# Moving the bias products from the setup block into the projection phase, and interleaving the key-weight chunks with the first key projections

A Trainium2 kernel in raw Bass, reviewed for correctness before it was run.

## The reference

~~~python
import numpy as np
import jax
import jax.numpy as jnp
def _softmax(x, axis=-1):
    return jax.nn.softmax(x, axis=axis)
def _gelu(x):
    return jax.nn.gelu(x, approximate=True)
def _silu(x):
    return jax.nn.silu(x)
def _sigmoid(x):
    return jax.nn.sigmoid(x)
def _layernorm(x, axis=-1, eps=1e-05):
    m = jnp.mean(x, axis=axis, keepdims=True)
    v = jnp.var(x, axis=axis, keepdims=True)
    return (x - m) / jnp.sqrt(v + eps)
def _scatter_add(tgt, idx, src, axis=0):
    return tgt.at[idx].add(src)
def _segment_sum(src, seg, n):
    return jax.ops.segment_sum(src, seg, n)
kernel_name = 'mk_flamingo_gated_d1_seqx_r4_c9df8a'
def setup_inputs(seed: int=0):
    np.random.seed(seed)
    _w = jnp.asarray
    def _rec_inputs():
        import jax
        import jax.numpy as jnp
        _rk = jax.random.key(seed)
        x = 7.22e-05 + 1 * jax.random.normal(jax.random.fold_in(_rk, 1), (16, 128, 1024), jnp.float32)
        _lenS = 128 - jax.random.randint(jax.random.fold_in(_rk, 7), (16,), 0, max(1, 128 // 4) + 1, jnp.int32)
        _lenS2 = 128 - jax.random.randint(jax.random.fold_in(_rk, 8), (16,), 0, max(1, 128 // 4) + 1, jnp.int32)
        _ctx_4096P = jax.random.normal(jax.random.fold_in(_rk, 11), (16, 16, 1024), jnp.float32)
        _ctx_4096c = jax.random.dirichlet(jax.random.fold_in(_rk, 511), 0.3 * jnp.ones((16,), jnp.float32), (16, 128))
        _ctx_4096t = jnp.einsum('bsk,bkd->bsd', _ctx_4096c, _ctx_4096P)
        _ctx_4096t = _ctx_4096t * jax.lax.rsqrt(jnp.mean(jnp.square(_ctx_4096t)) + 1e-12) * 0.953939
        ctx_4096 = 4.13588e-05 + 0.999923 * (_ctx_4096t + 0.3 * jax.random.normal(jax.random.fold_in(_rk, 611), (16, 128, 1024), jnp.float32))
        _g = jax.random.normal(jax.random.fold_in(_rk, 9001), (2, 1), jnp.float32)
        _g = jnp.sign(_g) * jnp.maximum(jnp.abs(_g), 1.0) + (_g == 0) * 1.0
        g_xattn = _g[0]
        g_ffn = _g[1]
        return (x, ctx_4096, g_xattn, g_ffn)
    x, ctx_4096, g_xattn, g_ffn = _rec_inputs()
    def _L0_xattn_setup():
        import jax, jax.numpy as jnp
        import numpy as np
        import math
        D_MODEL = 256
        NHEAD = 16
        MAX_SUP = 4
        DK = D_MODEL // NHEAD
        DM = D_MODEL * MAX_SUP
        B, S = (2, 256)
        key = jax.random.key(seed)
        ks = jax.random.split(key, 12)
        std = 0.02
        inp = {'q': jax.random.normal(ks[0], (B, S, DM), jnp.float32), 'k': jax.random.normal(ks[1], (B, S, DM), jnp.float32), 'v': jax.random.normal(ks[2], (B, S, DM), jnp.float32), 'Wq': jax.random.normal(ks[3], (DM, DM), jnp.float32) * std, 'bq': jnp.zeros((DM,), jnp.float32), 'Wk': jax.random.normal(ks[4], (DM, DM), jnp.float32) * std, 'bk': jnp.zeros((DM,), jnp.float32), 'Wv': jax.random.normal(ks[5], (DM, DM), jnp.float32) * std, 'bv': jnp.zeros((DM,), jnp.float32), 'interference': jax.random.normal(ks[6], (NHEAD, MAX_SUP, MAX_SUP), jnp.float32), 'amp': jnp.ones((1,), jnp.float32), 'Wo': jax.random.normal(ks[7], (DM, DM), jnp.float32) * std, 'bo': jnp.zeros((DM,), jnp.float32)}
        return inp
    _L0_xattn_all = _L0_xattn_setup()
    _L0_xattn_in = {k: v for k, v in _L0_xattn_all.items() if k in ('Wq', 'bq', 'Wk', 'bk', 'Wv', 'bv', 'interference', 'amp', 'Wo', 'bo')}
    del _L0_xattn_all
    def _L0_ffn_setup():
        import jax, jax.numpy as jnp
        import numpy as np
        import math
        B, S, IN, OUT = (4, 512, 1024, 1024)
        E, R, K = (8, 64, 128)
        SCALE = 64.0 / 64.0
        MULTIPLIER = 1.0
        key = jax.random.key(seed)
        ks = jax.random.split(key, 6)
        return {'x': jax.random.normal(ks[0], (B, S, IN), jnp.float32), 'W_org': jax.random.normal(ks[1], (OUT, IN), jnp.float32) * 0.02, 'lora_down': jax.random.normal(ks[2], (E, IN, R), jnp.float32) * 0.02, 'lora_up': jax.random.normal(ks[3], (E, R, OUT), jnp.float32) * 0.02, 'lora_keys': jax.random.normal(ks[4], (E, K), jnp.float32), 'Wq': jax.random.normal(ks[5], (K, IN), jnp.float32) * 0.02}
    _L0_ffn_all = _L0_ffn_setup()
    _L0_ffn_in = {k: v for k, v in _L0_ffn_all.items() if k in ('W_org', 'lora_down', 'lora_up', 'lora_keys', 'Wq')}
    del _L0_ffn_all
    return {'x': x, 'ctx_4096': ctx_4096, 'g_xattn': g_xattn, 'g_ffn': g_ffn, 'L0_xattn_Wq': _L0_xattn_in['Wq'], 'L0_xattn_bq': _L0_xattn_in['bq'], 'L0_xattn_Wk': _L0_xattn_in['Wk'], 'L0_xattn_bk': _L0_xattn_in['bk'], 'L0_xattn_Wv': _L0_xattn_in['Wv'], 'L0_xattn_bv': _L0_xattn_in['bv'], 'L0_xattn_interference': _L0_xattn_in['interference'], 'L0_xattn_amp': _L0_xattn_in['amp'], 'L0_xattn_Wo': _L0_xattn_in['Wo'], 'L0_xattn_bo': _L0_xattn_in['bo'], 'L0_ffn_W_org': _L0_ffn_in['W_org'], 'L0_ffn_lora_down': _L0_ffn_in['lora_down'], 'L0_ffn_lora_up': _L0_ffn_in['lora_up'], 'L0_ffn_lora_keys': _L0_ffn_in['lora_keys'], 'L0_ffn_Wq': _L0_ffn_in['Wq']}
def reference(x, ctx_4096, g_xattn, g_ffn, L0_xattn_Wq, L0_xattn_bq, L0_xattn_Wk, L0_xattn_bk, L0_xattn_Wv, L0_xattn_bv, L0_xattn_interference, L0_xattn_amp, L0_xattn_Wo, L0_xattn_bo, L0_ffn_W_org, L0_ffn_lora_down, L0_ffn_lora_up, L0_ffn_lora_keys, L0_ffn_Wq):
    import jax
    import jax.numpy as jnp
    def _L0_xattn_ref(q, k, v, Wq, bq, Wk, bk, Wv, bv, interference, amp, Wo, bo):
        import jax, jax.numpy as jnp
        import numpy as np
        import math
        D_MODEL = 256
        NHEAD = 16
        MAX_SUP = 4
        DK = D_MODEL // NHEAD
        DM = D_MODEL * MAX_SUP
        B, S = (2, 256)
        b, s, dm = q.shape
        H, M = (interference.shape[0], interference.shape[1])
        dk = dm // (H * M)
        def proj(x, W, bias):
            y = x @ W.T + bias
            y = y.reshape(b, s, H, dk, M)
            return jnp.transpose(y, (0, 2, 1, 3, 4))
        qh = proj(q, Wq, bq)
        kh = proj(k, Wk, bk)
        vh = proj(v, Wv, bv)
        def interfere(x):
            return x + 0.1 * amp[0] * jnp.einsum('bhsdi,hij->bhsdj', x, interference)
        qh, kh, vh = (interfere(qh), interfere(kh), interfere(vh))
        scores = jnp.einsum('bhqdm,bhkdm->bhqkm', qh, kh) / math.sqrt(dk)
        weights = jax.nn.softmax(scores, axis=3)
        out = jnp.einsum('bhqkm,bhkdm->bhqdm', weights, vh)
        out = jnp.transpose(out, (0, 2, 1, 3, 4)).reshape(b, s, dm)
        return out @ Wo.T + bo
    def _L0_ffn_ref(x, W_org, lora_down, lora_up, lora_keys, Wq):
        import jax, jax.numpy as jnp
        import numpy as np
        import math
        B, S, IN, OUT = (4, 512, 1024, 1024)
        E, R, K = (8, 64, 128)
        SCALE = 64.0 / 64.0
        MULTIPLIER = 1.0
        base = jnp.einsum('bsi,oi->bso', x, W_org)
        q = jnp.einsum('bi,ki->bk', x.mean(axis=1), Wq)
        scores = jnp.einsum('bk,ek->be', q, lora_keys) / math.sqrt(K)
        coeffs = jax.nn.softmax(scores, axis=-1)
        h = jnp.einsum('bsi,eir->bser', x, lora_down)
        delta = jnp.einsum('be,bser,ero->bso', coeffs, h, lora_up)
        return base + delta * (SCALE * MULTIPLIER)
    x = x + jnp.tanh(g_xattn[0]) * _L0_xattn_ref(_layernorm(x, axis=-1), ctx_4096, ctx_4096, L0_xattn_Wq, L0_xattn_bq, L0_xattn_Wk, L0_xattn_bk, L0_xattn_Wv, L0_xattn_bv, L0_xattn_interference, L0_xattn_amp, L0_xattn_Wo, L0_xattn_bo)
    x = x + jnp.tanh(g_ffn[0]) * _L0_ffn_ref(_layernorm(x, axis=-1), L0_ffn_W_org, L0_ffn_lora_down, L0_ffn_lora_up, L0_ffn_lora_keys, L0_ffn_Wq)
    return x
_drawn_inputs = setup_inputs
def setup_inputs(seed=0):
    import zlib
    import numpy as np
    out = dict(_drawn_inputs(seed))
    spreads = {'L0_xattn_bq': (0.0, 0.8),
     'L0_xattn_bk': (0.0, 0.8),
     'L0_xattn_bv': (0.0, 0.1),
     'L0_xattn_bo': (0.0, 0.1)}
    factors = {'L0_ffn_lora_keys': 8.0, 'L0_ffn_Wq': 8.0}
    for name, (base, spread) in spreads.items():
        noise = np.random.default_rng([zlib.crc32(name.encode()), seed]).standard_normal(out[name].shape)
        drawn = base * np.exp(spread * noise) if base else spread * noise
        out[name] = jnp.asarray(drawn.astype(out[name].dtype))
    for name, factor in factors.items():
        out[name] = (out[name] * factor).astype(out[name].dtype)
    return out
~~~

## The kernel before

This version passed the check below.

Parts that the change does not touch are left out, as marked.

~~~python
from contextlib import ExitStack
import concourse.bass as bass
from concourse import mybir
F32 = mybir.dt.float32
F32R = mybir.dt.float32r
ALU = mybir.AluOpType
ACT = mybir.ActivationFunctionType
AX = mybir.AxisListType
P = 128
EPS = 1e-5
class Job:
    def __init__(self, pe, dve, act=None, reads=0, pe_wait=None, act_wait=None, dve_wait=None,
                 act_pre=None, dve_pre=None):
        self.pe, self.dve, self.act, self.reads = pe, dve, act, reads
        self.pe_wait, self.act_wait, self.dve_wait = pe_wait, act_wait, dve_wait
        self.act_pre, self.dve_pre = act_pre, dve_pre
class Line:
    def __init__(self, banks, filled, scaled, emptied):
        self.banks, self.jobs = banks, []
        self.filled, self.scaled, self.emptied = filled, scaled, emptied
    def add(self, job):
        self.jobs.append(job)
        return len(self.jobs)
    def bank(self, n):
        return self.banks[n % len(self.banks)]
    def wait_filled(self, eng, end):
        eng.wait_ge(self.filled, sum(1 for job in self.jobs[:end] if job.pe))
    def run_tensor(self, pe):
        ring = len(self.banks)
        for n, job in enumerate(self.jobs):
            need = max(n + 1 - ring, job.reads, 0)
            if job.pe:
                if need:
# ... lines 34 to 37 left out
    def run_scalar(self, act):
        for n, job in enumerate(self.jobs):
            if job.act_pre:
                job.act_pre(act)
# ... lines 42 to 47 left out
    def run_vector(self, dve):
        scaled = 0
        for n, job in enumerate(self.jobs):
            if job.dve_pre:
                job.dve_pre(dve)
            if job.act:
                scaled += 1
# ... lines 55 to 60 left out
def build(nc, x, ctx_in, g_xattn, g_ffn, wq, bq, wk, bk, wv, bv, interference, amp, wo, bo,
          w_org, lora_down, lora_up, lora_keys, w_key, out):
    NB, S, D = x.shape
    NH, NM, _ = interference.shape
    DK = D // (NH * NM)
    HM = NH * NM
    NE, _, R = lora_down.shape
    NK = w_key.shape[0]
    T = NB * S
    KC = D // P
    GB = 4
    NG = NB // GB
    GT = GB * S
    HALF = 512
    LC = NE * R // P
    STACK = 3 * DK
    OCT = P // DK
    NOCT = HM // OCT
    PAIRS = HM // 2
# ... lines 80 to 83 left out
    k_stack = nc.dram_tensor("k_stack", (HM, 3, DK, T), F32, kind="Internal").ap()
    q_stack = nc.dram_tensor("q_stack", (HM, 3, DK, T), F32, kind="Internal").ap()
    v_pad = nc.dram_tensor("v_pad", (T, PAIRS * 2 * 32), F32, kind="Internal").ap()
    x_mid = nc.dram_tensor("x_mid", (T, D), F32, kind="Internal").ap()
    top = ExitStack()
    with top:
        def sem(name):
            return top.enter_context(nc.semaphore(name))
        def sb(name, shape, dt=F32, stack=top):
            return stack.enter_context(nc.sbuf_tensor(name, shape, dt))
        def arriving(name, rows, before=0):
            with ExitStack() as overlaid:
                if before:
                    sb(f"{name}_before", [P, before], stack=overlaid)
                tile = sb(name, [P, rows, D], stack=overlaid)
            return [tile[:, j, :] for j in range(rows)]
        banks = [top.enter_context(nc.psum_tensor(f"bank{i}", [P, HALF], F32)) for i in range(8)]
# ... lines 101 to 103 left out
        s_chain = sem("s_chain")
        chain = [0]
        def link(ins):
            chain[0] += 1
            ins.then_inc(s_chain, 1)
            nc.vector.wait_ge(s_chain, chain[0])
        def split_hi(hi, bank_ap, **kw):
            return nc.scalar.activation(hi, bank_ap, ACT.Copy, **kw)
        def split_lo(lo, bank_ap, hi):
            return nc.vector.tensor_tensor(lo, bank_ap, hi.bitcast(F32), ALU.subtract)
        def three_products(bank_ap, station, moving, chunks):
            last = None
            for i, k in enumerate(chunks):
                (sh, sl), (mh, ml) = station(k), moving(k)
                nc.tensor.matmul(bank_ap, sh, mh, start=(i == 0), stop=False)
                nc.tensor.matmul(bank_ap, sh, ml, start=False, stop=False)
                last = nc.tensor.matmul(bank_ap, sl, mh, start=False, stop=(i == len(chunks) - 1))
            return last
        place_a, place_b, place_c = (sb(f"place_{n}", [P, KC, D], F32R) for n in "abc")
        def half_place(place, i, width):
            part = place[:, i * KC // 2:(i + 1) * KC // 2, :]
            return part.rearrange("p a (b c) -> p (a b) c", c=width)
        proj = ExitStack()
        w0_hi, w0_lo = (sb(n, [P, KC, D], F32R, proj) for n in ("w0_hi", "w0_lo"))
        mix = sb("mix", [P, KC, P], stack=proj)
        bias_mixed = sb("bias_mixed", [P, 2, KC], stack=proj)
        bv_row = sb("bv_row", [P, D], stack=proj)
        NRAW = 3
        raw = [sb(f"raw{i}", [P, D], F32, proj) for i in range(NRAW)]
        tin = [sb(f"tin{i}", [P, D], F32, proj) for i in range(2)]
        s_raw = [sem(f"s_raw{i}") for i in range(NRAW)]
        s_tin = [sem(f"s_tin{i}") for i in range(2)]
        with ExitStack() as st, nc.Block() as block:
            jm = sb("jm", [NM, NH, NM], stack=st)
            amp4 = sb("amp4", [NM, 1], stack=st)
            braw = sb("braw", [3 * KC, P], stack=st)
            graw = sb("graw", [P, 2], stack=st)
            rowsel = sb("rowsel", [NM, P // NM, NM], stack=st)
            jrow = sb("jrow", [P, NH, NM], stack=st)
            group = sb("group", [P, P // NM], stack=st)
            bcol = sb("bcol", [P, 3 * KC], stack=st)
            bvb = sb("bvb", [P, KC, P], stack=st)
            s_in, s_id, s_ready, s_mm, s_g = (sem(n) for n in ("s_in", "s_id", "s_ready", "s_mm", "s_g"))
            @block.sync
            def _(sp):
                sp.dma_start(raw[0][:], wk[0:P, :]).then_inc(s_raw[0], 16)
                with nc.allow_non_contiguous_dma(reason="a few hundred small elements"):
                    sp.dma_start(jm[:], interference.rearrange("h i j -> i h j")).then_inc(s_in, 16)
                    sp.dma_start(amp4[:], amp.partition_broadcast(NM)).then_inc(s_in, 16)
                    sp.dma_start(graw[:, 0:1], g_xattn.partition_broadcast(P)).then_inc(s_in, 16)
                    sp.dma_start(graw[:, 1:2], g_ffn.partition_broadcast(P)).then_inc(s_in, 16)
                    for i, b in enumerate((bk, bq, bv)):
                        sp.dma_start(braw[i * KC:(i + 1) * KC, :],
                                     b.rearrange("(c i) -> c i", i=P)).then_inc(s_in, 16)
                for i in range(1, NRAW):
                    sp.dma_start(raw[i][:], wk[i * P:(i + 1) * P, :]).then_inc(s_raw[i], 16)
                for i in range(2):
                    sp.dma_start(tin[i][:], ctx_t[i * P:(i + 1) * P, :]).then_inc(s_tin[i], 16)
            @block.gpsimd
            def _(pool):
                pool.memset(ident[:], 0.0).then_inc(s_id, 1)
                pool.wait_ge(s_id, 1)
                pool.affine_select(out=ident[:], in_=ident[:], compare_op=ALU.not_equal, fill=1.0, base=0,
                                   pattern=[[-1, P]], channel_multiplier=1).then_inc(s_id, 1)
            @block.scalar
            def _(act):
                act.wait_ge(s_in, 7 * 16)
                act.activation(gates[:], graw[:], ACT.Tanh).then_inc(s_g, 1)
            @block.vector
            def _(dve):
                dve.wait_ge(s_in, 7 * 16)
                dve.wait_ge(s_id, 2)
                dve.tensor_copy(rowsel[:], ident[0:NM, 0:NM].unsqueeze(1).to_broadcast([NM, P // NM, NM]))
                dve.tensor_reduce(group[:], ident[:].rearrange("p (g f) -> p g f", f=NM), AX.X, ALU.add)
                link(dve.tensor_scalar(jm[:], jm[:], amp4[:, 0:1], 0.1, ALU.mult, ALU.mult))
                link(dve.tensor_tensor(jm[:], jm[:],
                                       ident[0:NM, 0:NM].unsqueeze(1).to_broadcast([NM, NH, NM]), ALU.add))
                dve.sem_inc(s_ready, 1)
                dve.wait_ge(s_mm, 2)
                dve.tensor_copy(jrow[:].rearrange("p h m -> p (h m)"), banks[0][:, 0:HM])
                link(dve.tensor_copy(bcol[:], banks[1][:, 0:3 * KC]))
                for c in range(KC):
                    for h2 in range(2):
                        width = P // 2
                        dst = mix[:, c, h2 * width:(h2 + 1) * width].rearrange("p (m d) -> p m d", m=NM)
                        dve.tensor_tensor(
                            dst, jrow[:, 2 * c + h2, :].unsqueeze(2).to_broadcast([P, NM, DK]),
                            group[:, h2 * DK:(h2 + 1) * DK].unsqueeze(1).to_broadcast([P, NM, DK]), ALU.mult)
                link(dve.tensor_copy(bvb[:], bcol[:, 2 * KC:3 * KC].unsqueeze(2).to_broadcast([P, KC, P])))
                dve.sem_inc(s_ready, 1)
                dve.wait_ge(s_mm, 3)
                dve.tensor_copy(bias_mixed[:, 0, :], banks[2][:, 0:KC])
                dve.tensor_scalar(bias_mixed[:, 1, :], banks[2][:, KC:2 * KC], DK ** -0.5, None, ALU.mult)
                dve.tensor_copy(bv_row[:, 0:HALF], banks[3][:])
                link(dve.tensor_copy(bv_row[:, HALF:D], banks[4][:]))
            @block.tensor
            def _(pe):
                pe.wait_ge(s_ready, 1)
                pe.wait_ge(s_in, 7 * 16)
                pe.matmul(banks[0][:, 0:HM], rowsel[:].rearrange("m g f -> m (g f)"),
                          jm[:].rearrange("i h j -> i (h j)"), start=True, stop=True).then_inc(s_mm, 1)
                pe.transpose(banks[1][:, 0:3 * KC], braw[:], ident[0:3 * KC, 0:3 * KC]).then_inc(s_mm, 1)
                pe.wait_ge(s_ready, 2)
                for a in range(2):
                    for c in range(KC):
                        pe.matmul(banks[2][:, a * KC + c:a * KC + c + 1], mix[:, c, :],
                                  bcol[:, a * KC + c:a * KC + c + 1], start=True, stop=True)
                for c in range(KC):
                    last = pe.matmul(banks[3 + c // 4][:, (c % 4) * P:(c % 4 + 1) * P], bvb[:, c, :],
                                     mix[:, c, :], start=True, stop=True)
                last.then_inc(s_mm, 1)
        class RawRing:
            def __init__(self, line, plan, tiles, sems, preloaded=0):
                self.line, self.plan, self.tiles, self.sems = line, plan, tiles, sems
                self.uses, self.last, self.preloaded = 0, {}, preloaded
            def take(self, src, ahead=0.5):
                slot, n = self.uses % len(self.tiles), self.uses // len(self.tiles) + 1
                free = self.last.get(slot, 0)
                def load(sp):
                    if free:
                        sp.wait_ge(self.line.emptied, free)
                    dst = self.tiles[slot][0:src.shape[0], 0:src.shape[-1]]
                    sp.dma_start(dst, src).then_inc(self.sems[slot], 16)
                if self.uses >= self.preloaded:
                    self.plan.append((free - ahead, load))
                self.uses += 1
                return slot, lambda eng: eng.wait_ge(self.sems[slot], 16 * n)
            def release(self, slot, end):
                self.last[slot] = end
        def weight_chunk(line, ring, w, c, w_hi, w_lo, mixed=None, reorder=None, reads=0):
            slot, landed = ring.take(w[c * P:(c + 1) * P, :])
            def reorder_inputs(act):
                tiles, done, ends = reorder
                landed(act)
                if c >= len(tiles):
                    line.wait_filled(act, ends[c - len(tiles)])
                act.activation(tiles[c % len(tiles)].rearrange("p (h m d) -> p h m d", h=NH, m=NM),
                               ring.tiles[slot][:].rearrange("p (h d m) -> p h m d", h=NH, m=NM), ACT.Copy).then_inc(done, 1)
            for half in range(2):
                def pe_fn(bank, half=half):
                    src = reorder[0][c % len(reorder[0])] if reorder else ring.tiles[slot]
                    for q in range(4):
                        rows = src[:, (4 * half + q) * P:(4 * half + q + 1) * P]
                        dst = bank[:, q * P:(q + 1) * P]
                        if mixed is not None:
                            last = nc.tensor.matmul(dst, rows, mixed[:, c, :], start=True, stop=True)
                        else:
                            last = nc.tensor.transpose(dst, rows, ident[:])
                    return last
                hi = w_hi[:, 4 * half:4 * half + 4, c * P:(c + 1) * P]
                lo = w_lo[:, 4 * half:4 * half + 4, c * P:(c + 1) * P]
                end = line.add(Job(
                    pe_fn, lambda bank, hi=hi, lo=lo: split_lo(lo, bank[:].rearrange("p (q r) -> p q r", q=4), hi),
                    act=lambda bank, hi=hi: split_hi(hi, bank[:].rearrange("p (q r) -> p q r", q=4)),
                    pe_wait=(lambda pe: pe.wait_ge(reorder[1], c + 1)) if reorder else landed, reads=reads))
            ring.release(slot, end)
            if reorder:
                reorder[2][c] = end
            return end, reorder_inputs
        def transpose_jobs(line, tile, wait, hi, lo, sums=None):
            for half in range(2):
                def pe_fn(bank, half=half):
                    for q in range(4):
                        k = 4 * half + q
                        last = nc.tensor.transpose(bank[:, q * P:(q + 1) * P], tile[:, k * P:(k + 1) * P], ident[:])
                    return last
                part = slice(4 * half, 4 * half + 4)
                flat_hi = hi[:, part, :].rearrange("p a b -> p (a b)")
                flat_lo = lo[:, part, :].rearrange("p a b -> p (a b)")
                def empty(bank, part=part, flat_hi=flat_hi, flat_lo=flat_lo):
                    if sums is not None:
                        nc.vector.tensor_reduce(sums[:, part, :], bank[:].rearrange("p (q s) -> p q s", q=4),
                                                AX.X, ALU.add)
                    return split_lo(flat_lo, bank[:], flat_hi)
                end = line.add(Job(pe_fn, empty, act=lambda bank, flat_hi=flat_hi: split_hi(flat_hi, bank[:]),
                                   pe_wait=wait))
            return end
        def inverse_root(dve, var, root, rstd, tmp):
            link(dve.reciprocal(rstd, root))
            link(dve.tensor_tensor(tmp, rstd, rstd, ALU.mult))
            link(dve.tensor_tensor(tmp, tmp, var, ALU.mult))
            link(dve.tensor_scalar(tmp, tmp, -0.5, 1.5, ALU.mult, ALU.add))
            link(dve.tensor_tensor(rstd, rstd, tmp, ALU.mult))
        class LayerNorm:
            def __init__(self, tag, stack):
                self.stats = sb(f"ln_stats_{tag}", [P, 2, 6], F32, stack)
                self.mv = sb(f"ln_mv_{tag}", [P, 2], F32, stack)
                self.root, self.rstd, self.tmp = (sb(f"ln_{n}_{tag}", [P, 1], F32, stack) for n in ("root", "rstd", "tmp"))
                self.s_stat, self.s_root, self.s_done = (sem(f"s_ln_{n}_{tag}") for n in ("stat", "root", "done"))
            def vector_steps(self, n, tile, landed):
                def pre(dve):
# ... lines 295 to 297 left out
                    for h in range(2):
                        last = dve.bn_stats(self.stats[:, h, :], tile[:, h * HALF:(h + 1) * HALF])
                    link(last)
                    link(dve.bn_aggr(self.mv[:], self.stats[:]))
                    dve.tensor_scalar(self.mv[:, 1:2], self.mv[:, 1:2], EPS, None, ALU.add).then_inc(self.s_stat, 1)
                    dve.wait_ge(self.s_root, n + 1)
                    inverse_root(dve, self.mv[:, 1:2], self.root[:], self.rstd[:], self.tmp[:])
                    dve.tensor_scalar(tile[:], tile[:], self.mv[:, 0:1], self.rstd[:, 0:1],
                                      ALU.subtract, ALU.mult).then_inc(self.s_done, 1)
                return pre
            def scalar_step(self, n):
# ... lines 309 to 312 left out
            def done(self, n):
                return lambda eng: eng.wait_ge(self.s_done, n + 1)
        def run_phase(block, line, plan, stores_end=None):
            @block.sync
            def _(sp):
                for _, step in sorted(plan, key=lambda e: e[0]):
                    step(sp)
                if stores_end:
                    stores_end(sp)
            @block.tensor
            def _(pe):
                line.run_tensor(pe)
            @block.scalar
            def _(act):
                line.run_scalar(act)
            @block.vector
            def _(dve):
                line.run_vector(dve)
        def new_line(tag):
            return Line(banks, sem(f"s_filled_{tag}"), sem(f"s_scaled_{tag}"), sem(f"s_emptied_{tag}"))
        def stacked(scratch, c, section, g):
            return scratch[c * OCT:(c + 1) * OCT, section, :, g * GT:(g + 1) * GT]
# ... lines 335 to 341 left out
        with proj, ExitStack() as st, nc.Block() as block:
            cT_hi, cT_lo, odd_hi, odd_lo = (
                half_place(place, i, P).rearrange("p (i k) c -> p i k c", i=GB)
                for place in (place_a, place_b) for i in range(2))
            wv_hi, wv_lo, wo_hi, wo_lo = place_b, place_c, place_a, place_c
            stage_hi = [sb(f"stage_hi{i}", [P, GT], F32R, st) for i in range(2)]
            stage_lo = [sb(f"stage_lo{i}", [P, GT], F32R, st) for i in range(2)]
            v_out = [sb(f"v_out{i}", [P, PAIRS // 2, 2, 32], F32, st) for i in range(2)]
            reordered = [v[:].rearrange("p q a d -> p (q a d)") for v in v_out]
            norm = LayerNorm("x", st)
            s_stage = [sem(f"s_stage{i}") for i in range(2)]
            s_vst = [sem(f"s_vst{i}") for i in range(2)]
            s_reordered = sem("s_reordered")
            line, plan = new_line("a"), []
            ring = RawRing(line, plan, raw, s_raw, preloaded=NRAW)
            def x_place(g):
                return (cT_hi, cT_lo) if g % 2 == 0 else (odd_hi, odd_lo)
            t_end = {}
            def load_input(n):
                slot, free = n % 2, t_end.get(n - 2, 0)
                src = ctx_t[n * P:(n + 1) * P, :] if n < NB else x_t[(n - NB) * P:(n - NB + 1) * P, :]
                def load(sp):
                    line.wait_filled(sp, free)
                    sp.dma_start(tin[slot][:], src).then_inc(s_tin[slot], 16)
                if n >= 2:
                    plan.append((free - 0.5, load))
            def ctx_jobs(b):
                load_input(b)
                t_end[b] = transpose_jobs(
                    line, tin[b % 2], lambda pe: pe.wait_ge(s_tin[b % 2], 16 * (b // 2 + 1)),
                    cT_hi[:, b % GB, :, :], cT_lo[:, b % GB, :, :])
            def x_norm(b, job):
                n = NB + b
                load_input(n)
                job.dve_pre = norm.vector_steps(
                    b, tin[n % 2], lambda dve: dve.wait_ge(s_tin[n % 2], 16 * (n // 2 + 1)))
                job.act_pre = norm.scalar_step(b)
            def x_jobs(b):
                hi, lo = x_place(b // GB)
                t_end[NB + b] = transpose_jobs(line, tin[b % 2], norm.done(b), hi[:, b % GB, :, :], lo[:, b % GB, :, :])
            staged = [0]
            def projection_job(weight_end, input_end, hi_in, lo_in, bias, scratch, c, g, lo_section):
                slot, use = staged[0] % 2, staged[0] // 2
                staged[0] += 1
                hi, lo = stage_hi[slot], stage_lo[slot]
                def pe_fn(bank):
                    return three_products(
                        bank[:], lambda k: (w0_hi[:, k, c * P:(c + 1) * P], w0_lo[:, k, c * P:(c + 1) * P]),
                        lambda k: (hi_in[:, :, k, :], lo_in[:, :, k, :]), range(KC))
                def stage_free(act):
                    if use:
                        act.wait_ge(s_stage[slot], 48 * use)
                job = Job(
                    pe_fn,
                    lambda bank: nc.vector.scalar_tensor_tensor(
                        out=lo[:], in0=bank[:], scalar=bias, in1=hi[:].bitcast(F32), op0=ALU.add, op1=ALU.subtract),
                    act=lambda bank: nc.scalar.activation(hi[:], bank[:], ACT.Identity, bias=bias),
                    reads=max(input_end, weight_end), act_wait=stage_free)
                end = line.add(job)
                def store(sp):
                    sp.wait_ge(line.emptied, end)
                    for section in range(3):
                        src = lo if section == lo_section else hi
                        sp.dma_start(scratch[c * OCT:(c + 1) * OCT, section, :, g * GT:(g + 1) * GT],
                                     src[:].bitcast(F32)).then_inc(s_stage[slot], 16)
                plan.append((end + 0.6, store))
                return job
            def k_job(g, c):
                return projection_job(wk_end, t_end[g * GB + GB - 1], cT_hi, cT_lo, bias_mixed[:, 0, c:c + 1],
                                      k_stack, c, g, 2)
            def q_job(g, c):
                return projection_job(wq_end, t_end[NB + g * GB + GB - 1], *x_place(g), bias_mixed[:, 1, c:c + 1],
                                      q_stack, c, g, 1)
            def v_job(b, half):
                n = 2 * b + half
                slot, use = n % 2, n // 2
                gslot = b % GB
                cols = slice(half * HALF, (half + 1) * HALF)
                def pe_fn(bank):
                    return three_products(
                        bank[:], lambda k: (cT_hi[:, gslot, k, :], cT_lo[:, gslot, k, :]),
                        lambda k: (wv_hi[:, k, cols], wv_lo[:, k, cols]), range(KC))
                def empty(bank):
                    def by_pair(ap):
                        return ap.rearrange("p (q a d) -> p q a d", a=2, d=DK)
                    for a in range(2):
                        last = nc.vector.tensor_tensor(v_out[slot][:, :, a, a * DK:(a + 1) * DK], by_pair(bank[:])[:, :, a, :],
                                                       by_pair(bv_row[:, cols])[:, :, a, :], ALU.add)
                    return last
                def stage_free(dve):
                    if use:
                        dve.wait_ge(s_vst[slot], 16 * use)
                job = Job(pe_fn, empty, reads=max(t_end[b], wv_end), dve_wait=stage_free)
                end = line.add(job)
                def store(sp):
                    sp.wait_ge(line.emptied, end)
                    width = PAIRS * 32
                    sp.dma_start(v_pad[b * P:(b + 1) * P, half * width:(half + 1) * width],
                                 v_out[slot][:].rearrange("p q a d -> p (q a d)")).then_inc(s_vst[slot], 16)
                plan.append((end + 0.6, store))
                return job
            for c in range(KC):
                wk_end, _ = weight_chunk(line, ring, wk, c, w0_hi, w0_lo, mixed=mix)
                if c % 2:
                    ctx_jobs(c // 2)
            line.jobs[0].dve_pre = lambda dve: [link(dve.memset(v[:], 0.0)) for v in v_out]
            for c in range(KC):
                k_job(0, c)
                wv_end, _ = weight_chunk(line, ring, wv, c, wv_hi, wv_lo, mixed=mix)
            for g in range(NG):
                for b in range(g * GB, (g + 1) * GB):
                    v_job(b, 0)
                    if g + 1 < NG:
                        v_job(b, 1)
                        ctx_jobs(b + GB)
                        continue
                    xb = b - g * GB
                    for c in (2 * xb, 2 * xb + 1):
                        wq_end, _ = weight_chunk(line, ring, wq, c, w0_hi, w0_lo, mixed=mix, reads=mix_scaled)
                    v_job(b, 1)
                    x_norm(xb, line.jobs[-4])
                    x_jobs(xb)
                if g + 1 < NG:
                    for c in range(KC):
                        job = k_job(g + 1, c)
                        if g + 2 == NG and c == 0:
                            def scale_mix(dve):
                                line.wait_filled(dve, wv_end)
                                link(dve.tensor_scalar(mix[:], mix[:], DK ** -0.5, None, ALU.mult))
                            job.dve_pre, mix_scaled = scale_mix, len(line.jobs)
            reorder = (reordered, s_reordered, {})
            for g in range(NG):
                for c in range(KC):
                    job = q_job(g, c)
                    if g + 1 < NG:
# ... lines 477 to 480 left out
                    else:
                        _, reorder_inputs = weight_chunk(line, ring, wo, c, wo_hi, wo_lo, reorder=reorder)
                        job.act_pre = reorder_inputs
                        if c == 0:
# ... lines 485 to 502 left out
        with ExitStack() as st, nc.Block() as block:
            KQ = 4
# ... lines 505 to 507 left out
            NP = 6
            prob = [sb(f"prob{i}", [P, 4, P], F32, st) for i in range(NP)]
            probT = [sb(f"probT{i}", [P, OCT, P], F32, st) for i in range(2)]
            NS = 8
# ... lines 512 to 520 left out
            NSC = 3
            sc_bank, pt_bank, pv_bank, o_bank = banks[0:NSC], banks[3:5], banks[5:7], banks[7]
            norm = LayerNorm("c", st)
            s_first = [sem(f"s_first{i}") for i in range(GB)]
# ... lines 525 to 534 left out
            QUADS = NB * HM // 4
            QB = HM // 4
            OCTS = NB * NOCT
            T_LAG, PV_LAG, EV_AT, O_AT = 4, 6, 14, 24
            STEPS = QB * (NB - 1) + O_AT + 2 * KC + 1
            def oct_in_pv(t):
                o = (t - PV_LAG) // 2
                return o if t >= PV_LAG and t % 2 == 0 and o < OCTS else None
            def half_in_ev(t):
                h = (t - EV_AT) // 8
                return h if t >= EV_AT and (t - EV_AT) % 8 == 0 and h < 2 * NB else None
            def chunk_in_o(t):
                j = t - O_AT
                return (j // QB, j % QB // KC, j % KC) if 0 <= j < QB * NB else None
            DN_OCT, DN_STEP = 16, 30
            NORM_AT = [QUADS + d for d in (2, 8, 13, 18)]
            def norm_in(t):
                return NORM_AT.index(t) if t in NORM_AT else None
            def out_bank(b, half):
                return sc_bank[half] if b == NB - 1 else o_bank
# ... lines 555 to 693 left out
            def _(dve):
                for i in range(0, KQ, 2):
                    dve.memset(k_in[i][:].bitcast(F32), 0.0).then_inc(s_zero[0], 1)
                for t in range(STEPS):
                    if t < QUADS:
                        dve.wait_ge(s_score, t + 1)
                        dve.tensor_reduce(negmax[:, t % NS, :], sc_bank[t % NSC][:].rearrange("p (j k) -> p j k", j=4),
                                          AX.X, ALU.max, negate=True).then_inc(s_max, 1)
                    if t == 2:
                        dve.wait_ge(s_bo, 16)
                        dve.tensor_scalar(bo_row[:], bo_row[:], gates[:, 0:1], None, ALU.mult).then_inc(s_bog, 1)
                    if 2 <= t < QUADS + 2:
                        n = (t - 2) % NS
# ... lines 707 to 723 left out
                    if done and done[2] == KC - 1:
# ... lines 725 to 730 left out
                        dve.scalar_tensor_tensor(out=x2[b % 2][:, cols], in0=out_bank(b, half)[:], scalar=gates[:, 0:1],
                                                 in1=xb[b % 2][:, cols], op0=ALU.mult, op1=ALU.add).then_inc(s_x2, 1)
                    if norm_in(t) is not None:
                        i = norm_in(t)
                        norm.vector_steps(i, first_y[i], lambda dve: dve.wait_ge(s_first[i], 16))(dve)
            @block.gpsimd
            def _(pool):
                for i in range(1, KQ, 2):
                    pool.memset(k_in[i][:].bitcast(F32), 0.0).then_inc(s_zero[1], 1)
                for t in range(QUADS + O_AT):
                    if t < QUADS:
                        pool.wait_ge(s_rec, t + 1)
                        pool.tensor_tensor(prob[t % NP][:], prob[t % NP][:],
                                           rec[:, t % NS, :].unsqueeze(2).to_broadcast([P, 4, P]), ALU.mult).then_inc(s_norm, 1)
                    b, step = (t - 18) // QB, (t - 18) % QB
                    if t >= 18 and b < NB and step in (0, 4):
                        half = step // 4
                        cols = slice(half * HALF, (half + 1) * HALF)
                        if half == 0:
                            pool.wait_ge(s_bog, 1)
                            pool.wait_ge(s_xb[b % 2], 16 * (b // 2 + 1))
                        pool.tensor_tensor(xb[b % 2][:, cols], xb[b % 2][:, cols], bo_row[:, cols], ALU.add).then_inc(s_xbo, 1)
                    n = chunk_in_dn(t - 1)
                    if n is not None:
# ... lines 755 to 757 left out
        with ExitStack() as st, nc.Block() as block:
# ... lines 759 to 790 left out
            ARRIVAL = [g * GB + i for g in range(NG) for i in ((0, 1, 2, 3) if g % 2 == 0 else (3, 0, 1, 2))]
            OUT_ORDER = [g * GB + i for g in range(NG) for i in ((1, 2, 3, 0) if g % 2 == 0 else (0, 1, 2, 3))]
            def slot_of(b):
                return b % GB + b // GB % 2
            def y_norm(n, job):
# ... lines 796 to 800 left out
                plan.append((free - 0.45, load))
                job.dve_pre = norm.vector_steps(n - GB, yin[slot], lambda dve: dve.wait_ge(s_yin[slot], 16 * (use + 1)))
                job.act_pre = norm.scalar_step(n - GB)
            def y_jobs(n):
                b = ARRIVAL[n]
                at = slot_of(b)
                tile, wait = (first_y[n], None) if n < GB else (yin[n % 2], norm.done(n - GB))
                t_end[b] = transpose_jobs(line, tile, wait, yT_hi[:, at, :, :], yT_lo[:, at, :, :],
                                          sums=msum[:, :, b % GB:b % GB + 1])
            def key_jobs():
                slot, landed = ring.take(lora_keys)
                end = line.add(Job(
                    lambda bank: nc.tensor.transpose(bank[:, 0:NE], arrive[slot][0:NE, 0:NK], ident[0:NE, 0:NE]),
                    lambda bank: nc.vector.tensor_copy(keysT[:], bank[:, 0:NE]), pe_wait=landed))
                ring.release(slot, end)
                slot2, landed2 = ring.take(w_key)
# ... lines 817 to 821 left out
                end = line.add(Job(pe_fn, lambda bank: nc.vector.tensor_copy(key_w[:].rearrange("p k e -> p (k e)"),
                                                                             bank[:, 0:KC * NE]),
                                   pe_wait=landed2, reads=end))
                ring.release(slot2, end)
                return end
# ... lines 827 to 837 left out
            def score_job(g):
# ... lines 839 to 842 left out
                def score_dve(bank):
                    link(nc.vector.tensor_reduce(smax[:], bank[0:GB, 0:NE], AX.X, ALU.max, negate=True))
                    link(nc.vector.tensor_scalar(score[:], bank[0:GB, 0:NE], smax[:, 0:1], None, ALU.add))
                    nc.vector.sem_inc(s_small, 1)
                    nc.vector.wait_ge(s_smalle, g + 1)
                    link(nc.vector.reciprocal(ssum[:], ssum[:]))
                    link(nc.vector.tensor_scalar(coef[:], expo[:], ssum[:, 0:1], None, ALU.mult))
# ... lines 850 to 886 left out
            def out_job(n, half, h_end):
# ... lines 888 to 890 left out
                def station(k):
                    if k == KC:
                        nc.tensor.wait_ge(line.emptied, h_end)
                    return (yT_hi[:, at, k, :], yT_lo[:, at, k, :]) if k < KC else (h_hi[:, k - KC, tok], h_lo[:, k - KC, tok])
                def moving(k):
                    return (wg_hi[:, k, cols], wg_lo[:, k, cols]) if k < KC else (up_hi[:, k - KC, cols], up_lo[:, k - KC, cols])
                part = raw_d[slot][:, cols]
                job = Job(
                    lambda bank: three_products(bank[:], station, moving, range(KC + LC)),
                    lambda bank: nc.vector.scalar_tensor_tensor(
                        out=part, in0=bank[:], scalar=gates[:, 1:2], in1=part, op0=ALU.mult, op1=ALU.add),
                    reads=base_end, dve_wait=lambda dve: dve.wait_ge(s_xres[slot], 16 * (n // 2 + 1)))
                end = line.add(job)
                if half == 0:
# ... lines 905 to 958 left out
_INS = ['x', 'ctx_4096', 'g_xattn', 'g_ffn', 'L0_xattn_Wq', 'L0_xattn_bq', 'L0_xattn_Wk', 'L0_xattn_bk',
        'L0_xattn_Wv', 'L0_xattn_bv', 'L0_xattn_interference', 'L0_xattn_amp', 'L0_xattn_Wo', 'L0_xattn_bo',
        'L0_ffn_W_org', 'L0_ffn_lora_down', 'L0_ffn_lora_up', 'L0_ffn_lora_keys', 'L0_ffn_Wq']
def kernel(**inputs):
# ... lines 963 to 967 left out
    for name in _INS:
        a = np.ascontiguousarray(inputs[name])
        arrays[f"in_{name}"] = a
        args.append(nc.dram_tensor(f"in_{name}", a.shape, mybir.dt.from_np(a.dtype), kind="ExternalInput").ap())
    args.append(nc.dram_tensor("out_x", inputs['x'].shape, F32, kind="ExternalOutput").ap())
# ... lines 973 to 976 left out
~~~

## The change

The setup block now stops once the mixing matrix and the transposed bias columns exist. The products that give `bias_mixed` and `bv_row` become three ordinary jobs of the projection line, with `v_out[0]` lent as scratch for the broadcast value bias. Only three key-weight chunks are prepared before the first key projections. The other five are prepared between those projections, each of which waits only for the chunk holding its own output columns. This shortens the serial start and lets weight preparation overlap the first matmuls.

~~~diff
--- before.py
+++ after.py
@@ -127,8 +127,9 @@
         w0_hi, w0_lo = (sb(n, [P, KC, D], F32R, proj) for n in ("w0_hi", "w0_lo"))
         mix = sb("mix", [P, KC, P], stack=proj)
         bias_mixed = sb("bias_mixed", [P, 2, KC], stack=proj)
         bv_row = sb("bv_row", [P, D], stack=proj)
+        bcol = sb("bcol", [P, 3, KC], stack=proj)
         NRAW = 3
         raw = [sb(f"raw{i}", [P, D], F32, proj) for i in range(NRAW)]
         tin = [sb(f"tin{i}", [P, D], F32, proj) for i in range(2)]
         s_raw = [sem(f"s_raw{i}") for i in range(NRAW)]
@@ -140,10 +141,8 @@
             graw = sb("graw", [P, 2], stack=st)
             rowsel = sb("rowsel", [NM, P // NM, NM], stack=st)
             jrow = sb("jrow", [P, NH, NM], stack=st)
             group = sb("group", [P, P // NM], stack=st)
-            bcol = sb("bcol", [P, 3 * KC], stack=st)
-            bvb = sb("bvb", [P, KC, P], stack=st)
             s_in, s_id, s_ready, s_mm, s_g = (sem(n) for n in ("s_in", "s_id", "s_ready", "s_mm", "s_g"))
             @block.sync
             def _(sp):
                 sp.dma_start(raw[0][:], wk[0:P, :]).then_inc(s_raw[0], 16)
@@ -180,39 +179,23 @@
                                        ident[0:NM, 0:NM].unsqueeze(1).to_broadcast([NM, NH, NM]), ALU.add))
                 dve.sem_inc(s_ready, 1)
                 dve.wait_ge(s_mm, 2)
                 dve.tensor_copy(jrow[:].rearrange("p h m -> p (h m)"), banks[0][:, 0:HM])
-                link(dve.tensor_copy(bcol[:], banks[1][:, 0:3 * KC]))
+                link(dve.tensor_copy(bcol[:].rearrange("p a c -> p (a c)"), banks[1][:, 0:3 * KC]))
                 for c in range(KC):
                     for h2 in range(2):
                         width = P // 2
                         dst = mix[:, c, h2 * width:(h2 + 1) * width].rearrange("p (m d) -> p m d", m=NM)
                         dve.tensor_tensor(
                             dst, jrow[:, 2 * c + h2, :].unsqueeze(2).to_broadcast([P, NM, DK]),
                             group[:, h2 * DK:(h2 + 1) * DK].unsqueeze(1).to_broadcast([P, NM, DK]), ALU.mult)
-                link(dve.tensor_copy(bvb[:], bcol[:, 2 * KC:3 * KC].unsqueeze(2).to_broadcast([P, KC, P])))
-                dve.sem_inc(s_ready, 1)
-                dve.wait_ge(s_mm, 3)
-                dve.tensor_copy(bias_mixed[:, 0, :], banks[2][:, 0:KC])
-                dve.tensor_scalar(bias_mixed[:, 1, :], banks[2][:, KC:2 * KC], DK ** -0.5, None, ALU.mult)
-                dve.tensor_copy(bv_row[:, 0:HALF], banks[3][:])
-                link(dve.tensor_copy(bv_row[:, HALF:D], banks[4][:]))
             @block.tensor
             def _(pe):
                 pe.wait_ge(s_ready, 1)
                 pe.wait_ge(s_in, 7 * 16)
                 pe.matmul(banks[0][:, 0:HM], rowsel[:].rearrange("m g f -> m (g f)"),
                           jm[:].rearrange("i h j -> i (h j)"), start=True, stop=True).then_inc(s_mm, 1)
                 pe.transpose(banks[1][:, 0:3 * KC], braw[:], ident[0:3 * KC, 0:3 * KC]).then_inc(s_mm, 1)
-                pe.wait_ge(s_ready, 2)
-                for a in range(2):
-                    for c in range(KC):
-                        pe.matmul(banks[2][:, a * KC + c:a * KC + c + 1], mix[:, c, :],
-                                  bcol[:, a * KC + c:a * KC + c + 1], start=True, stop=True)
-                for c in range(KC):
-                    last = pe.matmul(banks[3 + c // 4][:, (c % 4) * P:(c % 4 + 1) * P], bvb[:, c, :],
-                                     mix[:, c, :], start=True, stop=True)
-                last.then_inc(s_mm, 1)
         class RawRing:
             def __init__(self, line, plan, tiles, sems, preloaded=0):
                 self.line, self.plan, self.tiles, self.sems = line, plan, tiles, sems
                 self.uses, self.last, self.preloaded = 0, {}, preloaded
@@ -406,9 +389,9 @@
                                      src[:].bitcast(F32)).then_inc(s_stage[slot], 16)
                 plan.append((end + 0.6, store))
                 return job
             def k_job(g, c):
-                return projection_job(wk_end, t_end[g * GB + GB - 1], cT_hi, cT_lo, bias_mixed[:, 0, c:c + 1],
+                return projection_job(wk_end[c], t_end[g * GB + GB - 1], cT_hi, cT_lo, bias_mixed[:, 0, c:c + 1],
                                       k_stack, c, g, 2)
             def q_job(g, c):
                 return projection_job(wq_end, t_end[NB + g * GB + GB - 1], *x_place(g), bias_mixed[:, 1, c:c + 1],
                                       q_stack, c, g, 1)
@@ -439,15 +422,45 @@
                     sp.dma_start(v_pad[b * P:(b + 1) * P, half * width:(half + 1) * width],
                                  v_out[slot][:].rearrange("p q a d -> p (q a d)")).then_inc(s_vst[slot], 16)
                 plan.append((end + 0.6, store))
                 return job
+            def bias_jobs():
+                spread = v_out[0][:].rearrange("p q a d -> p (q a d)").rearrange("p (c j) -> p c j", c=KC)
+                def columns(bank):
+                    for c in range(KC):
+                        last = nc.tensor.matmul(bank[:, 2 * c:2 * c + 2], mix[:, c, :], bcol[:, 0:2, c], start=True, stop=True)
+                    return last
+                def take_columns(bank):
+                    by_chunk = bank[:, 0:2 * KC].rearrange("p (c a) -> p a c", a=2)
+                    nc.vector.tensor_copy(bias_mixed[:, 0, :], by_chunk[:, 0, :])
+                    nc.vector.tensor_scalar(bias_mixed[:, 1, :], by_chunk[:, 1, :], DK ** -0.5, None, ALU.mult)
+                    return nc.vector.tensor_copy(spread, bcol[:, 2, :].unsqueeze(2).to_broadcast([P, KC, P]))
+                end = line.add(Job(columns, take_columns))
+                for half in range(2):
+                    def row(bank, half=half):
+                        for q in range(4):
+                            c = 4 * half + q
+                            last = nc.tensor.matmul(bank[:, q * P:(q + 1) * P], spread[:, c, :], mix[:, c, :], start=True, stop=True)
+                        return last
+                    line.add(Job(row, lambda bank, half=half: nc.vector.tensor_copy(
+                        bv_row[:, half * HALF:(half + 1) * HALF], bank[:]), reads=end))
+            wk_end = {}
+            def wk_chunk(c):
+                wk_end[c], _ = weight_chunk(line, ring, wk, c, w0_hi, w0_lo, mixed=mix)
+            wk_chunk(0)
+            bias_jobs()
+            ctx_jobs(0)
+            wk_chunk(1)
+            ctx_jobs(1)
+            wk_chunk(2)
+            for b in range(2, GB):
+                ctx_jobs(b)
             for c in range(KC):
-                wk_end, _ = weight_chunk(line, ring, wk, c, w0_hi, w0_lo, mixed=mix)
-                if c % 2:
-                    ctx_jobs(c // 2)
-            line.jobs[0].dve_pre = lambda dve: [link(dve.memset(v[:], 0.0)) for v in v_out]
-            for c in range(KC):
-                k_job(0, c)
+                job = k_job(0, c)
+                if c == 0:
+                    job.dve_pre = lambda dve: [link(dve.memset(v[:], 0.0)) for v in v_out]
+                if c + 3 < KC:
+                    wk_chunk(c + 3)
                 wv_end, _ = weight_chunk(line, ring, wv, c, wv_hi, wv_lo, mixed=mix)
             for g in range(NG):
                 for b in range(g * GB, (g + 1) * GB):
                     v_job(b, 0)
~~~

## The check

The check is the build for the chip, then a run in the instruction-level simulator with its race detector on. The run must end, and the outputs must be finite and agree with the reference within bounds. The ways it can end:

A. it passes
B. a data race: two accesses to the same memory (SBUF, PSUM or DRAM) that nothing orders, a PSUM bank conflict among them
C. a semaphore race: a wait that different increments can meet, or an increment or clear that is not ordered with a wait and can change what the wait sees
D. deadlock or hang: instructions wait on each other for ever, whether the build finds the cycle, the simulator stops, or the run times out
E. NaN or inf turns up in an output or on the way
F. wrong values: finite, but they differ from the reference by more than the check allows
G. a read of memory that was never written or still holds another tile's data, or an access out of bounds
H. the build refuses the kernel: no space, an operand or instruction that the hardware rules do not allow, or a check of the builder such as low-precision accumulation
I. the chip stops the program with an error

## The review, before the run

**Setup block to projection block: `mix`, `bcol`.** This is the place that deserves the least trust. PE used to wait for `s_ready` 2, which came after a linked DVE copy behind the `mix` writes. Now the sixteen `dve.tensor_tensor` writes of `mix` are the last DVE work of the block, with no semaphore. `wk_chunk(0)` and `columns` read `mix` on PE with only the block boundary between.

The passing version already needs a barrier there. The attention block's `pool.memset(k_in[i]...)` starts with no wait, on memory taken over from the projection phase, in which Pool did nothing. The all-engine barrier is made of drains and waits, so unsignalled DVE writes should have landed. `bcol` was also linked before the `mix` writes.

**Setup counts.** `s_mm` gets two increments and DVE waits for 2. `s_ready` gets one and PE waits for 1. No reader of `bvb` or of the third `s_mm` value remains.

**Column job (job 3).** `bcol[:, 0:2, c]` is a [128, 2] moving operand giving bank columns 2c and 2c+1. The view `"p (c a) -> p a c"` puts bk at a=0 and bq at a=1, matching load order `(bk, bq, bv)`. Every matmul is a closed group on its own columns, and the 16 columns read are all written. The q bias uses unscaled `mix` times `DK ** -0.5`, as before. `scale_mix` comes much later, behind `wait_filled(dve, wv_end)`; the last wk chunk is queued before the last wv chunk.

**`spread` in `v_out[0]`.** Its size is 16·2·32 = 1024 = KC·P. DVE writes it last in job 3, and `emptied` is attached to that copy. Jobs 4 and 5 carry `reads=end` (3), so PE waits for the copy. The zeroing of `v_out` moved to `k_job(0, 0)`'s `dve_pre`. DVE reaches it after waiting for jobs 4 and 5 to be filled, so PE has finished reading. It still precedes the first `v_job`, and `link` waits for it.

**`bias_mixed`, `bv_row`.** `k_job(0, 0)` is job 18 and its PE work waits for `emptied` 17. ACT and DVE reach the bias through its `filled`. `v_job` comes later still.

**Per-chunk `wk_end[c]`.** `weight_chunk` writes `w_hi[:, 4*half:..., c*P:(c+1)*P]` for all eight k, exactly the columns that `projection_job` c reads. Chunks 0–2 precede the loop and chunk c+3 is queued in trip c, so the key always exists. For example, `k_job(0, 3)` is job 33 and reads chunk end 20.

PE reading one chunk while ACT writes a later one touches disjoint bytes in interleaved strides. The passing version already had DVE reading one chunk of `w0_hi` while ACT wrote the next, so the detector must resolve strides.

**Rings and SP order.** Raw uses run wk0, wk1, wk2, wk3, wv0, wk4, wv1 and so on, with the first three preloaded in the right slots. Loads fall at keys 1.5, 8.5, 12.5, 19.5, 21.5, each waiting for the slot's last job to be emptied. Input tiles 2 and 3 load at 6.5 and 10.5. Each waits on a job whose own loads have smaller keys. Stores needed by `stage_free` also come earlier, so there is no cycle.

**Line accounting.** Jobs without `act` already exist (`v_job`, `key_jobs`), so the `scaled` count is unaffected. The bank ring is still eight deep.

**Space.** The visible projection tiles take about 204 KiB plus roughly 0.9 KiB of small tiles, the new 96 bytes included, against about 208 KiB usable (the Trainium skill's SBUF page). Borrowing `v_out[0]` avoids another 4 KiB.

**Numerics.** The bias products use the same fp32 operands and contractions. Only placement and order change.

Chances: A 0.87, B 0.05, C 0.01, D 0.015, E 0.005, F 0.02, G 0.01, H 0.015, I 0.005.

Forecast: A

## The result

The version passed the check.

## Which parts matter

Each of these was run through the same check:

- the change without its part at lines 410 to 449 (from `return projection_job(wk_end, t_end[g * GB + GB - 1], cT_hi, cT_lo, bi`) of the kernel before: read memory that it had not written, or went out of bounds ("RuntimeError: Attempt to read data for sbuf tensor bias_mixed (id: 14) accessed memory that's uninitialized")

## Why

**Producer moved, consumer unchanged.** The setup block no longer writes `bias_mixed` or `bv_row`, so in the printed code `bias_jobs` is their only writer. The run with lines 410 to 449 left out decides this for `bias_mixed`. Without those jobs the simulator stopped on an uninitialised read of `bias_mixed`, because `k_job` still takes its bias from there.

**Order of `bias_mixed`.** Job numbers follow from the code. `wk_chunk(0)` gives 1 and 2, the bias jobs 3 to 5, and `ctx_jobs(0)` 6 and 7. `wk_chunk(1)` is 8 and 9, `ctx_jobs(1)` 10 and 11, `wk_chunk(2)` 12 and 13, and the last two contexts 14 to 17. `k_job(0, 0)` is job 18 and passes `reads=max(input_end, weight_end)`, which is 17. PE therefore starts it only after job 3 has been emptied, and ACT and DVE read the bias behind that matmul.

**The borrowed `v_out[0]`.** `spread` is written by the copy that `take_columns` returns, so job 3's completion stands for it. Jobs 4 and 5 carry `reads=end`. Without it, `max(n + 1 - ring, job.reads, 0)` would be 0 for both, and PE could read `spread` before the copy (not run).

**The zeroing of `v_out`.** It moved from job 1 to `job.dve_pre` of `k_job(0, 0)`. DVE reaches it only after emptying jobs 4 and 5, whose matmuls are then finished. Had it stayed on `line.jobs[0]`, the later copy would have overwritten the zeros. Each `v_job` rewrites only the `a * DK:(a + 1) * DK` halves, so bias values would have gone out with `v_pad` (not run).

**Layout of the bias columns.** Each matmul writes `bank[:, 2 * c:2 * c + 2]`, and the view `"p (c a) -> p a c"` separates the two biases again. Reading the first `KC` columns as the key bias, as the old layout allowed, would have mixed the two biases into finite wrong values (not run). All 16 columns read are written, each by a closed matmul.

**Weight chunks.** `weight_chunk` c fills the output columns `c * P:(c + 1) * P` for every k, which is all that `k_job(g, c)` reads of the weights. Chunks 0 to 2 precede the loop, and trip c queues chunk c + 3, so `wk_end[c]` exists whenever it is used. For `k_job(0, 3)`, job 33, the chunk ends at job 20 and the eight-bank ring already asks for 25. Later chunks go to disjoint columns, and the race detector reported nothing.

**The block boundary.** The sixteen writes of `mix` now end the DVE's setup work with no `link` after them, and PE reads `mix` in the next block. The pass shows that the simulator treats the boundary between the two blocks as ordering them.

**Not settled.** No run removes `reads=end`, the moved memset or the per-chunk waits one at a time. The left-out run stops at its first error, so it says nothing about `bv_row`. The waits inside `run_tensor`, `run_scalar` and `run_vector` are partly left out, and their form is inferred from the arguments printed.

## On a chip

The simulator pass leaves open whether the unsignalled `mix` writes have landed when PE reads them in the next block. The Trainium skill's PSUM page says that a drain waits for the engine to go fully idle, but the instructions that a block end emits are not shown. No chip run is shown.

## The review in hindsight

The forecast was right. The deciding steps were the job numbers and the three orderings drawn from them: "Jobs 4 and 5 carry `reads=end` (3)", the zeroing that DVE reaches only after jobs 4 and 5, and "`k_job(0, 0)` is job 18 and its PE work waits for `emptied` 17". The left-out run agrees that `bias_jobs` is what fills `bias_mixed`.

One step was weaker than it sounded. The claim that the passing version already needs a barrier rests on `k_in` lying "on memory taken over from the projection phase", and the allocation of `k_in` is not printed. The pass supports the conclusion about the boundary; it does not prove that step.

## What to carry to other kernels

When work moves from a setup block into a later pipeline, list every tile the removed code wrote and find its new writer before each reader; the run with the new jobs left out failed on exactly such a tile. If the moved work borrows another tile as scratch, number the jobs and check three orders: scratch written before it is read, read before the tile is reset, and reset before the tile's own use. Check also what the shortened block now ends with, since writes that a semaphore used to cover may rest on the block boundary alone.
